# A change to a kernel

A Trainium2 kernel in raw Bass. Each change is traced through the code before it is run; then its result is given, and at the end why.

## The inputs

From the reference program:

~~~python
kernel_name = 'mk_gnn_preln_d2_gnn_r32_a006a5'
~~~

The reference program's inputs, by name, type and shape:

~~~text
x: float32 [3125, 64]
src: int32 [103125]
dst: int32 [103125]
edge_attr_32: float32 [103125, 32]
L0_gnn_W_att: float32 [4, 64, 64]
L0_gnn_a_src: float32 [4, 64]
L0_gnn_a_dst: float32 [4, 64]
L0_gnn_W_g: float32 [64, 64]
L0_gnn_b_g: float32 [64]
L0_gnn_W_w: float32 [128, 64]
L0_gnn_b_w: float32 [64]
L1_gnn_W1: float32 [5, 64, 128]
L1_gnn_b1: float32 [5, 128]
L1_gnn_W2: float32 [5, 128, 64]
L1_gnn_b2: float32 [5, 64]
L1_gnn_We1: float32 [5, 32, 64]
L1_gnn_be1: float32 [5, 64]
L1_gnn_We2: float32 [5, 64, 64]
L1_gnn_be2: float32 [5, 64]
L1_gnn_res_w: float32 [5]
L1_gnn_dot_scale: float32 [5]
L1_gnn_ln_g: float32 [5, 64]
L1_gnn_ln_b: float32 [5, 64]
~~~

## The kernel

This version passes the check below. Parts that the changes do not touch are left out, as marked.

~~~python
from contextlib import ExitStack
import numpy as np
import concourse.bass as bass
from concourse import mybir
from concourse.alu_op_type import AluOpType as ALU
ACT = mybir.ActivationFunctionType
AX = mybir.AxisListType
F32 = mybir.dt.float32
BF16 = mybir.dt.bfloat16
F16 = mybir.dt.float16
I32 = mybir.dt.int32
P = 128
N, F, E, ED = 3125, 64, 103125, 32
H, L = 4, 5
F2 = 2 * F
K = 8
SL = 4
T = -(-E // (P * K)) * K
EP = P * T
CH = T // K
LOOPS = CH // SL - 1
FULL = LOOPS * SL
LAST = E - (P - 1) * T
ON_ACT = 4
KPE = (2, 3)
KMAX = max(KPE)
WIDE = sum(KPE) * P
PE_COLS = CH * KMAX
PIECES = 4
NJ = 25
NJA = 20
HOT = 2 * NJA * WIDE // 2
PAIRS = (5 * CH + 1) // 2
LH = 1
K1 = 2
T0 = T // 2
NQ = N // NJ
GJ = 5
NG = NJ // GJ
W1R = F + H
W2R = 2 * F + 1
WH = F + 1
WG = F + H * WH
BIG = 1.0e38
MID = N // 2
NEG = 0.2
LEAK = 0.1
EPS = 1e-5
# ... lines 49 to 51 left out
CN = C_B1 + 1
CE = P
CW = CN + CE
CE1 = 2 * P
class Steps:
    def __init__(self, eng, sem, base=0):
        self.eng, self.sem, self.base, self.n = eng, sem, base, 0
    def done(self, ins):
        self.n += 1
        ins.then_inc(self.sem, 1)
        return self.n
    def wait(self, n):
        self.eng.wait_ge(self.sem, self.base + n)
    def then(self, ins):
        self.wait(self.done(ins))
def build(nc, x, src, dst, attr, W_att, a_src, a_dst, W_g, b_g, W_w, b_w, W1, b1, W2, b2, We1, be1, We2, be2,
          res_w, dot_scale, ln_g, ln_b, out):
    ctx = ExitStack()
    with ctx:
        def sb(name, shape, dt=F32):
            return ctx.enter_context(nc.sbuf_tensor(name, shape, dt))
        def sem(name):
            return ctx.enter_context(nc.semaphore(name))
        def dram(name, shape, dt=F32):
            return nc.dram_tensor(name, shape, dt, kind="Internal").ap()
# ... lines 77 to 90 left out
        mask = sb("mask", [P, T])
# ... lines 92 to 137 left out
        msg2 = stage[:, 0:2 * K * WG].rearrange("p (b k w) -> p b k w", b=2, k=K)
        run2 = stage[:, 2 * K * WG:].rearrange("p (b k w) -> p b k w", b=2, k=K)
# ... lines 140 to 142 left out
        after = 2 * K * WG
# ... lines 144 to 148 left out
        be1_c = sb("be1_c", [P, L])
# ... lines 150 to 165 left out
        used = [HOT - NJ * WG]
        def part(width):
            used[0] += width
            return stage[:, used[0] - width:used[0]]
# ... lines 170 to 237 left out
        psum = ctx.enter_context(nc.psum_tensor("psum", [P, 8, 512], F32))
# ... lines 239 to 262 left out
        hopcopy, msg_steps, gat_steps = sem("hopcopy"), sem("msg_steps"), sem("gat_steps")
# ... lines 264 to 274 left out
        at_ps, at_sb, ya_ps, ya_sb, e_ready, edge_steps = (sem(n) for n in (
            "at_ps", "at_sb", "ya_ps", "ya_sb", "e_ready", "edge_steps"))
        e1_zero, e1_in, bc_used = sem("e1_zero"), sem("e1_in"), sem("bc_used")
        be_leak_set, ya_z = sem("be_leak_set"), sem("ya_z")
# ... lines 279 to 294 left out
        def chunk_rows(rows, c, width):
            return rows[0:EP, :].rearrange("(p t) w -> p t w", p=P)[:, bass.ds(c * K, K), 0:width]
        def uses(s, n=SL):
            return len(range(s, CH, n))
        def node_rows(table):
            return table.rearrange("(q j) w -> q j w", j=NJ)
        def hot_at(pair, j):
            b = pair % 2
            return hot_a[:, b, j, :] if j < NJA else hot_b[b][:, j - NJA, :]
        def msgg(n):
            return psum[:, n % 2, :].rearrange("p (f k) -> p f k", k=K)
        def found(n):
            b = n % 2
            return psum[:, 4 + b:6 + b, :].rearrange("p b n -> p (b n)").rearrange("p (m n) -> p m n", n=2 * P)[:, 0:KPE[b], 0:3 * F]
        def found1(c):
            return psum[:, 3 + 3 * (c % 2), 0:K1 * 3 * W1R].rearrange("p (m n) -> p m n", n=3 * W1R)
        def halves(g):
            return (g + 1) * LH if g < CH else CH * LH + (g - CH + 1) * (L - LH)
        def ya(n):
            return psum[:, n % 3 if n < CH * LH else (n - CH * LH) % (L - LH), :]
        def nth(g, i):
            return halves(g - 1) + i
        def pass_of(g):
            return (0, g, attr_nat, attr_c, act_ring1[:, g % 2], e1_hop, 0, LH) if g < CH else \
                (1, g - CH, attr2_nat, attr2_c, act_ring2[:, (g - CH) % 2], e1_gat, LH, L - LH)
        def tail_at(g):
            return psum[0:NQ, (4, 5, 6, 1, 4)[g], 0:GJ * F]
        def sum_done(n):
            return 5 * n + 1
        def msg_done(n):
            return 5 * n + 2
        def carry_done(n):
            return 5 * n + 3
        def run_done(n):
            return 5 * n + 5
        def grp(g):
            return slice(g * GJ, (g + 1) * GJ)
        block = ctx.enter_context(nc.Block())
        @block.sync
        def _(sp):
            sp.dma_start(xin[:, :, :], x.rearrange("(q j) f -> q j f", j=NJ)).then_inc(x_in, 16)
            sp.dma_start(watt[:, :, :], W_att.rearrange("h i o -> i h o")).then_inc(att_in, 16)
            with nc.allow_non_contiguous_dma(reason="two vectors of 256 elements"):
                sp.dma_start(avec[:, 0, :], a_src.rearrange("h o -> o h")).then_inc(att_in, 16)
                sp.dma_start(avec[:, 1, :], a_dst.rearrange("h o -> o h")).then_inc(att_in, 16)
            sp.wait_ge(pads_set, 3)
            for to, of in ((src_i, src), (dst_i, dst)):
                sp.dma_start(to[0:P - 1, :], of[0:(P - 1) * T].rearrange("(p t) -> p t", p=P - 1))\
                    .then_inc(edges_in, 16)
                sp.dma_start(to[P - 1:P, 0:LAST], of[(P - 1) * T:E].rearrange("(p t) -> p t", p=1))\
                    .then_inc(edges_in, 16)
            with nc.allow_non_contiguous_dma(reason="first edge of each row"):
                sp.dma_start(next_i[0:P - 2, :], dst[T:(P - 1) * T].rearrange("(p t) -> p t", t=T)[:, 0:1]).then_inc(edges_in, 16)
                sp.dma_start(next_i[P - 2:P - 1, :], dst[(P - 1) * T:(P - 1) * T + 1].rearrange("(p t) -> p t", p=1))\
# ... lines 349 to 360 left out
            for a in range(2):
                sp.dma_start(half[:, a, :], zeros[:, :]).then_inc(ed_zeroed, 16)
            for rows, width in ((rows1, F), (rows2, WG), (rowsg, F)):
                sp.dma_start(rows[EP:EP + 1, :], zeros[0:1, 0:width]).then_inc(ed_zeroed, 16)
# ... lines 365 to 385 left out
            with nc.allow_non_contiguous_dma(reason="bias vectors"):
# ... lines 387 to 391 left out
                for q in range(2):
                    sp.dma_start(be1_c[q * F:(q + 1) * F, :], be1.rearrange("l d -> d l")).then_inc(e1_in, 16)
            def store_acts(g):
                a, c, _, _, ring, _, l0, layers = pass_of(g)
                for i in range(layers):
                    sp.wait_ge(ya_sb, nth(g, i) + 1)
                    sp.dma_start(acts[l0 + i, c, :, :], ring[:, i, :]).then_inc(act_out[a][c % 2], 16)
            def load_nat(g):
                _, c, nat, _, _, _, _, _ = pass_of(g)
                b = g % 2
                to = nat[:, b, :].rearrange("p (k d) -> p k d", d=ED)
                if g >= 2:
                    sp.wait_ge(at_ps, g - 1)
                most = attr[0:(P - 1) * T, :].rearrange("(p t) d -> p t d", p=P - 1)[:, c * K:(c + 1) * K, :]
                for lo, hi in ((0, P - 16), (P - 16, P - 1)):
                    sp.dma_start(to[lo:hi, :, :], most[lo:hi, :, :]).then_inc(nat_in[b], 16)
                last_rows = attr_last[c * K:(c + 1) * K, :].rearrange("(p k) d -> p k d", p=1)
                sp.dma_start(to[P - 1:P, :, :], last_rows).then_inc(nat_in[b], 16)
            def load_cols1(pair):
                if pair >= 2:
                    sp.wait_ge(hot1_done, pair - 1)
                for d in range(2):
                    at = (2 * pair + d) % CH * KMAX
                    of = pe_src[at + KMAX - K1:at + KMAX, :].rearrange("m e -> (m e)")
                    sp.dma_start(src_row1[:, pair % 2, d * K1 * P:(d + 1) * K1 * P], of.partition_broadcast(NQ))\
                        .then_inc(src1_in[pair % 2], 16)
            sp.wait_ge(pe_src_out, 48)
            sp.wait_ge(bc_used, 2)
# ... lines 420 to 425 left out
            for c in range(CH):
                if c % 2 == 0 and c + 4 <= CH:
                    load_cols1((c + 4) // 2)
                if c + 2 < CH:
# ... lines 430 to 432 left out
                sp.dma_start(chunk_rows(rows1, c, F), run1[:, c % SL, :, :]).then_inc(rows1_out[c % SL], 16)
            load_nat(CH)
            load_nat(CH + 1)
            for g in range(NG):
                sp.wait_ge(t2_ready, g + 1)
                if g == 0:
                    sp.wait_ge(t2h_ready, 1)
                sp.dma_start(node_rows(table2)[:, grp(g), :], t2[:, grp(g), :]).then_inc(t2_out, 16)
            sp.wait_ge(ed_scattered, NJ * 16)
            sp.wait_ge(cross_sb, NJ)
            sp.dma_start(sm_a, ed_edges[0:EP, :].rearrange("(p t) h -> p t h", p=P)).then_inc(edx_in, 16)
            load_nat(CH + 2)
            store_acts(CH)
            for c in range(CH):
                if c + 3 < CH:
                    load_nat(CH + c + 3)
                if c + 1 < CH:
                    store_acts(CH + c + 1)
                sp.wait_ge(gat_steps, (c + 3) * K)
                sp.dma_start(chunk_rows(rows2, c, WG), run2[:, c % 2, :, :]).then_inc(rows2_out[c % 2], 16)
            sp.wait_ge(zero_set, 1)
            loads = [(pack[0:F, :, C_W1:C_W1 + F2], W1.rearrange("l d m -> d l m")),
                     (pack[F:P, :, C_W1:C_W1 + F2], W1.rearrange("l d m -> d l m")),
                     (pack[:, :, C_W2:C_W2 + F], W2.rearrange("l m d -> m l d")),
                     (pack[:, :, C_B1], b1.rearrange("l m -> m l"))]
            for q in range(2):
                loads.append((pack[q * F:(q + 1) * F, :, CN + q * F:CN + (q + 1) * F], We2.rearrange("l d e -> d l e")))
            assert len(loads) == N_PACK
            with nc.allow_non_contiguous_dma(reason="bias vectors"):
                for to, of in loads:
                    sp.dma_start(to, of).then_inc(pack_in, 16)
            def load_edges(l, c):
                n = l * CH + c
                s = n % SL
                if n >= SL:
                    sp.wait_ge(e_ready, n - SL + 1)
                sp.dma_start(act_in[:, s, :], acts[l, c, :, :]).then_inc(act_ready[s], 16)
                if n % 2 == 0:
                    if n >= SL:
                        sp.wait_ge(hot_done, n // 2 - 1)
                    for d in range(2):
                        at = (n + d) % CH * KMAX
                        of = pe_src[at + KMAX - KPE[d]:at + KMAX, :].rearrange("m e -> (m e)")
                        sp.dma_start(src_row[:, n // 2 % 2, d * KPE[0] * P:(d * KPE[0] + KPE[d]) * P],
                                     of.partition_broadcast(NQ)).then_inc(src_in[n // 2 % 2], 16)
            def store_g(l, c):
                n = l * CH + c
                sp.wait_ge(rows_ready, n + 1)
                sp.dma_start(chunk_rows(rowsg, c, F), run1[:, n % SL, :, :]).then_inc(rowsg_out[n % SL], 16)
            def store_table(l):
                for g in range(NG):
                    sp.wait_ge(h_sb, l * NG + (g + 1))
                    sp.dma_start(node_rows(tableh)[:, grp(g), :], hsb[:, grp(g), :]).then_inc(table_out, 16)
            for a, layers in ((0, LH), (1, L - LH)):
                for b in range(2):
                    sp.wait_ge(act_out[a][b], 16 * layers * uses(b, 2))
            sp.wait_ge(pe_src_out, 48)
            sp.wait_ge(x_ready, NG)
# ... lines 491 to 506 left out
        def _(pool):
            def settle():
                pool.sem_inc(passed[0], 1)
# ... lines 510 to 530 left out
            pool.iota(node_id[:, :], [[1, NJ]], base=-MID, channel_multiplier=NJ,
                      allow_small_or_imprecise_dtypes=True).then_inc(node_id_set, 1)
            pool.iota(q_row[:, :], [[NJ, NQ]], base=0, channel_multiplier=0,
                      allow_small_or_imprecise_dtypes=True).then_inc(consts_set, 1)
            pool.iota(j_row[:, :], [[1, NJ]], base=0, channel_multiplier=0,
                      allow_small_or_imprecise_dtypes=True).then_inc(consts_set, 1)
            pool.iota(dst16[:, T:T + 1], [[0, 1]], base=0, channel_multiplier=1,
                      allow_small_or_imprecise_dtypes=True).then_inc(consts_set, 1)
            pool.iota(bound[:, :], [[T, P]], base=T, channel_multiplier=0,
                      allow_small_or_imprecise_dtypes=True).then_inc(consts_set, 1)
            pool.iota(spare[:, :], [[1, NJ]], base=EP, channel_multiplier=NJ,
                      allow_small_or_imprecise_dtypes=True).then_inc(consts_set, 1)
            pool.memset(ones[:, :], 1.0).then_inc(consts_set, 1)
            pool.memset(t2[:, :, 2 * F:], 1.0).then_inc(consts_set, 1)
            pool.memset(run1[:, SL - 1, K - 1, :], 0.0).then_inc(consts_set, 1)
            pool.memset(run2[:, 1, K - 1, :], 0.0).then_inc(consts_set, 1)
            pool.memset(be_rows[:, :, :], 0.0).then_inc(consts_set, 1)
            pool.memset(ones16[:, :], 1.0).then_inc(consts_set, 1)
            pool.memset(last_i[:, :], EP).then_inc(consts_set, 1)
            pool.iota(slot_i[:, :], [[1, NJ]], base=EP, channel_multiplier=NJ).then_inc(consts_set, 1)
            def gather_chunk(c, s, table, ring, ready, cols):
                for k in range(cols):
                    pool.indirect_dma_start(ring[:, s, k, :], None, table,
                                            bass.IndirectOffsetOnAxis(ap=src_i[:, c * K + k:c * K + k + 1], axis=0))\
                        .then_inc(ready[s], 16)
            def gather_nodes(rows, to, arrived):
                for j in range(NJ):
                    pool.indirect_dma_start(to[:, j, :], None, rows,
                                            bass.IndirectOffsetOnAxis(ap=last_i[:, j:j + 1], axis=0))\
                        .then_inc(arrived[j // GJ], 16)
# ... lines 561 to 581 left out
            pool.indirect_dma_start(ed0[:, :], None, ed_nodes,
                                    bass.IndirectOffsetOnAxis(ap=dst_i[:, 0:1], axis=0)).then_inc(ed0_in, 16)
            pool.wait_ge(t2_out, NG * 16)
            settle()
# ... lines 586 to 593 left out
            for b in range(2):
                pool.wait_ge(act_out[1][b], 16 * (L - LH) * uses(b, 2))
            settle()
            gather_nodes(rows2, agg2_all, agg_in)
# ... lines 598 to 612 left out
        def es_group(act, copy, g):
            act.wait_ge(h0_T, g + 1)
            copy(hT[:, :, :], psum[0:F, 2:4, :].rearrange("p b n -> p (b n)")[:, 0:GJ * P]
                 .rearrange("p (k n) -> p k n", n=P)[:, :, 0:NQ]).then_inc(h0_Tsb, 1)
            act.wait_ge(es_ps, g + 1)
            scores = psum[0:NQ, 1, 64:64 + GJ * 2 * H].rearrange("q (k h) -> q k h", k=GJ)
            copy(t1[:, grp(g), F:F + H], scores[:, :, 0:H]).then_inc(es_sb, 1)
            copy(ed_sb[:, grp(g), :], scores[:, :, H:2 * H]).then_inc(es_sb, 1)
        @block.scalar
        def _(act):
            copy = nc.scalar.copy
            def settle():
                act.sem_inc(passed[2], 1)
            def ln_sqrt(g):
                return nc.scalar.activation(st_std[:, g % 2, :], st_var[:, g % 2, :], ACT.Sqrt, scale=1.0 / F, bias=eps_f[:, 0:1])
            act.wait_ge(early_set, 2)
            for g in range(NG):
# ... lines 630 to 636 left out
                if g == NG - 1:
                    act.wait_ge(src_T_ps, 1)
                    copy(src_T[:, 0:2, :], psum[:, 6, 0:2 * P].rearrange("p (i e) -> p i e", i=2))
                    copy(src_T[0:PE_COLS - 2 * P, 2, :], psum[0:PE_COLS - 2 * P, 6, 2 * P:3 * P]).then_inc(src_T_sb, 1)
                es_group(act, copy, g)
            copy(t2[:, :, F:2 * F], t1[:, :, 0:F]).then_inc(t2h_ready, 1)
            act.wait_ge(weights_in, N_WEIGHTS * 16)
            act.wait_ge(consts_set, N_CONSTS)
            def copy_attr(g):
                _, _, _, to, _, _, _, _ = pass_of(g)
                act.wait_ge(at_ps, g + 1)
                if g >= 2:
                    act.wait_ge(ya_ps, halves(g - 2))
                    settle()
                copy(to[:, g % 2, :], psum[:, 4 + g % 2, 0:2 * P]).then_inc(at_sb, 1)
            def leaked(g):
                a, c, _, _, ring, _, l0, layers = pass_of(g)
                for i in range(layers):
                    act.wait_ge(ya_ps, nth(g, i) + 1)
                    if c >= 2:
                        act.wait_ge(act_out[a][c % 2], 16 * layers * (c // 2))
                        settle()
                    nc.scalar.activation(ring[:, i, :], ya(nth(g, i)), ACT.Identity,
                                         bias=be_leak[:, l0 + i:l0 + i + 1], scale=LEAK).then_inc(ya_z, 1)
            act.wait_ge(e1_in, 160)
            nc.scalar.mul(be_leak[:, :], be1_c[:, :], LEAK).then_inc(be_leak_set, 1)
            act.wait_ge(be_leak_set, 1)
            copy_attr(0)
            for c in range(CH):
                if c + 1 < CH:
                    copy_attr(c + 1)
                leaked(c)
                act.wait_ge(g1_ready[c % SL], 16 * (K - K1) * (c // SL + 1))
                act.wait_ge(sum1_done, c + 1)
                settle()
                copy(es_w[:, c * K:(c + 1) * K, :], gather1[:, c % SL, :, F:F + H]).then_inc(es_done, 1)
            for j in range(NJ):
                act.wait_ge(cross_T, j + 1)
                copy(cross[:, j, :], psum[:, 2 + j % 2, 0:NQ]).then_inc(cross_sb, 1)
            copy_attr(CH)
            act.wait_ge(wgT_ps, 1)
            copy(wgT[:, :], psum[0:F, 6, 0:F]).then_inc(wgT_sb, 1)
            act.wait_ge(fold_ps, 1)
            nc.scalar.mul(fold[:, 0:2, :], psum[:, 7, 0:2 * F].rearrange("p (c f) -> p c f", c=2), 1.0 / H).then_inc(fold_sb, 1)
            copy(fold[0:F, 2, :], psum[0:F, 7, 2 * F:3 * F]).then_inc(fold_sb, 1)
            copy(fold_b[:, :], psum[0:1, 7, 3 * F:4 * F]).then_inc(fold_sb, 1)
            act.wait_ge(w_arg, 1)
            nc.scalar.activation(es_w[:, :, :], es_w[:, :, :], ACT.Exp).then_inc(w_ready, 1)
            def messages(c, s, n):
                act.wait_ge(g2_ready[s], n * (16 * K))
                act.wait_ge(gat_steps, (c + 1) * K)
                settle()
                for k in range(ON_ACT):
                    for h in range(H):
                        weight = es_w[:, bass.ds(c * K + k, 1), h]
                        nc.scalar.activation(msg2[:, s % 2, k, F + h * WH:F + (h + 1) * WH], gather2[:, s, k, F:W2R],
                                             ACT.Copy, scale=weight)
                copy(msg2[:, s % 2, :, 0:F], gather2[:, s, :, 0:F]).then_inc(hopcopy, 1)
                if c + 2 < CH:
                    copy_attr(CH + c + 2)
                if c + 1 < CH:
                    leaked(CH + c + 1)
            copy_attr(CH + 1)
            leaked(CH)
            act.wait_ge(w_ready, 1)
            for i in range(LOOPS):
                for s in range(SL):
                    messages(i * SL + s, s, i + 1)
            for c in range(FULL, CH):
                messages(c, c % SL, c // SL + 1)
            for j in range(NJ):
                act.wait_ge(aT_ps, j + 1)
                copy(aT[:, j % 2, 0:2, :], psum[:, 5 + j % 2, 0:2 * P].rearrange("p (c q) -> p c q", c=2)[:, :, 0:NQ])
                copy(aT[0:F, j % 2, 2, :], psum[0:F, 5 + j % 2, 2 * P:2 * P + NQ]).then_inc(aT_sb, 1)
                if j >= GJ and j % GJ == 3:
                    act.wait_ge(ln_var, NG + j // GJ)
                    ln_sqrt(j // GJ - 1).then_inc(ln_std, 1)
            def node_weights(l):
                copy(cur_n[:, :], pack[:, bass.ds(l, 1), 0:CN].rearrange("p a c -> p (a c)")).then_inc(cur_n_ready, 1)
            def edge_weights(l):
                copy(cur[:, :], pack[:, bass.ds(l, 1), CN:].rearrange("p a c -> p (a c)")).then_inc(cur_ready, 1)
                copy(cur_be[:, :], be_parts[:, bass.ds(l, 1), :].rearrange("p a f -> p (a f)")).then_inc(cur_ready, 1)
            def copy_xT(l, g):
                act.wait_ge(xT_ps, l * NG + (g + 1))
                copy(xT[:, 0:2, :], psum[:, 0, 0:2 * P].rearrange("p (m n) -> p m n", n=P)[:, :, 0:NQ])
                copy(xT[0:F, 2, :], psum[0:F, 0, 2 * P:2 * P + NQ]).then_inc(xT_sb, 1)
            def biased(l, g):
                act.wait_ge(y_ps, l * NG + (g + 1))
                b = g % 2 if l == 0 else 0
                for u in range(2):
                    of = psum[:, 2 + 3 * b + u, 0:(3 - u) * P].rearrange("p (m n) -> p m n", n=P)[:, :, 0:NQ]
                    ins = nc.scalar.activation(z2[b][:, u::2, :], of, ACT.Identity, bias=cur_n[:, C_B1:C_B1 + 1])
                ins.then_inc(z_sb, 1)
            def edge_acts(l):
                def spread_mask(c):
                    n = l * CH + c
                    if n >= 2:
                        act.wait_ge(edge_steps, run_done(n - 2))
                    of = mask[:, c * K + 1:(c + 1) * K].unsqueeze(1).to_broadcast([P, F, K - 1])
                    copy(mask_x[:, n % 2, :, 1:K], of).then_inc(mask_set, 1)
                def by_rows(c):
                    n = l * CH + c
                    s = n % SL
                    act.wait_ge(edge_steps, run_done(n))
                    if n >= SL:
                        act.wait_ge(rowsg_out[s], 16 * (n // SL))
                        settle()
                    copy(run1[:, s, :, :], run_t[:, n % 2, :, :].rearrange("p f k -> p k f")).then_inc(rows_ready, 1)
# ... lines 745 to 786 left out
        def _(pe):
            mm = nc.tensor.matmul
            def settle():
                pe.sem_inc(passed[1], 1)
# ... lines 791 to 801 left out
            def transpose_group(x_tile, bank, signal):
                for k in range(GJ):
                    ins = nc.tensor.transpose(psum[0:F, bank + k // 4, (k % 4) * P:(k % 4) * P + NQ],
                                              x_tile[:, k, :], ident[0:NQ, 0:NQ])
                ins.then_inc(signal, 1)
# ... lines 807 to 809 left out
            for g in range(NG):
# ... lines 811 to 819 left out
                for k in range(GJ):
                    ins = mm(psum[0:NQ, 1, 64 + k * 2 * H:64 + (k + 1) * 2 * H], hT[:, k, :], vvec[:, :],
                             start=True, stop=True)
                ins.then_inc(es_ps, 1)
                if g + 1 < NG:
# ... lines 825 to 827 left out
            for a in range(2):
                ins = mm(psum[:, 0, a * P:(a + 1) * P], ones[:, :], diag[:, a, :], start=True, stop=True)
            ins.then_inc(bc_ready, 1)
            def rows_of(i):
                j, a = i // 2, i % 2
                pe.wait_ge(row_hot_set, j + 1)
                if i:
                    pe.wait_ge(counted, i)
                mm(psum[0:NQ, 7, 0:T0 + a], row_hot[:, j % 2, :], dst16[:, a * T0:(a + 1) * T0 + a], start=True, stop=True)\
                    .then_inc(count_ps, 1)
            def transpose_attr(g):
                _, _, nat, _, _, _, _, _ = pass_of(g)
                b = g % 2
                pe.wait_ge(nat_in[b], 48 * (g // 2 + 1))
                if g >= 2:
                    pe.wait_ge(at_sb, g - 1)
                settle()
                for u in range(2):
                    ins = nc.tensor.transpose(psum[:, 4 + b, u * P:(u + 1) * P], nat[:, b, u * P:(u + 1) * P], ident[:, :])
                ins.then_inc(at_ps, 1)
            def first_halves(g):
                _, _, _, of, _, e1, _, layers = pass_of(g)
                pe.wait_ge(at_sb, g + 1)
                settle()
                for i in range(layers):
                    n = nth(g, i)
                    ahead = 3 if n < CH * LH else L - LH
                    if n >= ahead:
                        pe.wait_ge(ya_sb, n - ahead + 1)
                        settle()
                    for u in range(2):
                        ins = mm(ya(n)[:, u * 2 * P:(u + 1) * 2 * P], e1[:, i, u * P:(u + 1) * P], of[:, g % 2, :],
                                 start=True, stop=True)
                    ins.then_inc(ya_ps, 1)
            def look_up1(c):
                pe.wait_ge(hot1_done, c // 2 + 1)
                if c >= 2:
                    pe.wait_ge(sum1_done, c - 1)
                settle()
                for m in range(K1):
                    at = (c % 2 * K1 + m) * P
                    for j in range(NJ):
                        ins = mm(found1(c)[:, m, :], hot1[c // 2 % 2 * NJ + j][:, at:at + P],
                                 parts1[:, j, :, :].rearrange("q a w -> q (a w)"), start=(j == 0), stop=(j == NJ - 1))
                ins.then_inc(found1_ps, 1)
            pe.wait_ge(bc_used, 2)
            pe.wait_ge(e1_in, 160)
            pe.wait_ge(src_T_sb, 1)
            pe.wait_ge(parts1_ready, NG)
            transpose_attr(0)
            look_up1(0)
            for c in range(CH):
                if c + 1 < CH:
# ... lines 881 to 886 left out
                elif c == 2 * NJ + 1:
                    pe.wait_ge(incl_ready, 1)
                    mm(psum[0:NQ, 7, 0:1], shift[0:NQ, 0:NQ], incl[:, NJ - 1:NJ], start=True, stop=True).then_inc(before_ps, 1)
            pe.wait_ge(at_sb, CH)
            pe.wait_ge(ya_sb, CH * LH)
            pe.wait_ge(crossq_ready, 1)
            for j in range(NJ):
# ... lines 894 to 896 left out
            def tails_group(g, tail, ready, used, base):
                if g == NG - 1:
                    pe.wait_ge(used, base + 1)
                    settle()
                for k in range(GJ):
                    ins = mm(tail_at(g)[:, k * F:(k + 1) * F], cross[:, g * GJ + k, :], tail, start=True, stop=True)
                ins.then_inc(ready, 1)
            def tails(tail, ready, used, base):
                for g in range(NG):
                    tails_group(g, tail, ready, used, base)
            for a in range(2):
                pe.wait_ge(diag4_ready, a + 1)
                mm(psum[:, a, :], ones[:, :], diag4[:, :, :].rearrange("p h n -> p (h n)"),
                   start=True, stop=True).then_inc(bc4_ready, 1)
            pe.wait_ge(cross_sb, NJ)
            pe.wait_ge(hop_steps, CH * K)
# ... lines 913 to 915 left out
            pe.wait_ge(c1_used, NG)
            transpose_attr(CH)
            pe.wait_ge(weights_in, N_WEIGHTS * 16)
            nc.tensor.transpose(psum[0:F, 6, 0:F], wg_sb[:, :], ident[0:F, 0:F]).then_inc(wgT_ps, 1)
            for c in range(2):
                mm(psum[:, 7, c * F:(c + 1) * F], wattT[:, 2 * c:2 * c + 2, :].rearrange("o h i -> o (h i)"), ww_sb[:, 0, :],
                   start=True, stop=True)
            mm(psum[0:1, 7, 3 * F:4 * F], ones[0:1, 0:1], bw_row[0:1, :], start=True, stop=False)
            mm(psum[0:1, 7, 3 * F:4 * F], bg_col[:, :], ww_sb[:, 1, :], start=False, stop=True)
            pe.wait_ge(wgT_sb, 1)
            mm(psum[0:F, 7, 2 * F:3 * F], wgT[:, :], ww_sb[:, 1, :], start=True, stop=True).then_inc(fold_ps, 1)
            pe.wait_ge(w_arg, 1)
            for c in range(CH):
                if c + 1 < CH:
                    transpose_attr(CH + c + 1)
                first_halves(CH + c)
            pe.wait_ge(ya_sb, halves(2 * CH - 1))
            pe.wait_ge(at_sb, 2 * CH)
            pe.wait_ge(gat_steps, (CH + 2) * K)
            settle()
            pe.wait_ge(fold_sb, 3)
            mm(psum[0:NQ, 7, 0:F], ones[0:1, 0:NQ], fold_b[0:1, :], start=True, stop=True).then_inc(fold_ps, 1)
            tail2 = run2[:, (CH - 1) % 2, K - 1, :]
            def tails2(g):
                if g:
                    pe.wait_ge(c2_used, g)
                for k in range(GJ):
                    ins = mm(psum[0:NQ, k, 0:WG], cross[:, g * GJ + k, :], tail2, start=True, stop=True)
                ins.then_inc(c2_ready, 1)
            tails2(0)
            for i in range(NJ + 1):
                if i < NJ:
                    if i % GJ == 0:
                        if i // GJ + 1 < NG:
                            tails2(i // GJ + 1)
                        pe.wait_ge(cat2_ready, i // GJ + 1)
                    if i >= 2:
                        pe.wait_ge(aT_sb, i - 1)
                    for c in range(3):
                        w = P if c < 2 else F
                        ins = nc.tensor.transpose(psum[0:w, 5 + i % 2, c * P:c * P + NQ],
                                                  cat2[:, i // GJ % 2, i % GJ, c * P:c * P + w], ident[0:NQ, 0:NQ])
                    ins.then_inc(aT_ps, 1)
                if i:
                    j = i - 1
                    g, k = j // GJ, j % GJ
                    if k == 0:
                        pe.wait_ge(fold_sb, 4)
                    if k == 0 and g:
                        pe.wait_ge(x1_used, g)
                    o = psum[0:NQ, 7, k * F:(k + 1) * F]
# ... lines 967 to 972 left out
            def transpose_x(l, g):
                pe.wait_ge(x_ready, l * NG + (g + 1))
                settle()
                for m in range(3):
                    of = xg[:, g * GJ + 2 * m:min(g * GJ + 2 * m + 2, (g + 1) * GJ), :].rearrange("q k f -> q (k f)")
                    w = of.shape[-1]
                    ins = nc.tensor.transpose(psum[0:w, 0, m * P:m * P + NQ], of, ident[0:NQ, 0:NQ])
                ins.then_inc(xT_ps, 1)
            def first_product(l, g, banks):
                pe.wait_ge(xT_sb, l * NG + (g + 1))
                settle()
                for k in range(GJ):
                    half = slice(k % 2 * F, k % 2 * F + F)
                    ins = mm(psum[:, banks + k % 2, k // 2 * P:k // 2 * P + NQ], cur_n[half, C_W1:C_W1 + F2], xT[half, k // 2, :],
                             start=True, stop=True)
                ins.then_inc(y_ps, 1)
            def second_product(l, g, of):
                pe.wait_ge(y_sb, l * NG + (g + 1))
                if g:
                    pe.wait_ge(h_sb, l * NG + g)
                settle()
                for k in range(GJ):
                    ins = mm(psum[0:NQ, 7, k * F:(k + 1) * F], of[:, k, :], cur_n[:, C_W2:C_W2 + F], start=True, stop=True)
                ins.then_inc(h_ps, 1)
            def node_mlp_first():
                pe.wait_ge(cur_n_ready, 1)
                settle()
                pe.wait_ge(x1_used, NG)
                transpose_x(0, 0)
                for g in range(NG + 1):
                    if g < NG:
                        first_product(0, g, 2 + g % 2 * 3)
                    if g + 1 < NG:
                        transpose_x(0, g + 1)
                    if g:
                        second_product(0, g - 1, yp2[(g - 1) % 2])
            def node_mlp(l, tail):
                pe.wait_ge(cur_n_ready, l + 1)
                settle()
                for g in range(NG):
                    transpose_x(l, g)
                    first_product(l, g, 2)
                    if g == 0:
                        tails_group(NG - 1, tail, cg_ready, cg_used, (l - 1) * NG)
                    second_product(l, g, yp)
# ... lines 1018 to 1054 left out
            def tail_g(l):
                return run1[:, (l * CH + CH - 1) % SL, K - 1, :]
# ... lines 1057 to 1065 left out
        def _(dve):
# ... lines 1067 to 1070 left out
            def per_node(v, g, width=F):
                return v[:, grp(g)].unsqueeze(2).to_broadcast([NQ, GJ, width])
            def centred(xs, g):
                return stt(cen[:, g % 2, :, :], xs, float(F), st_sum[:, g % 2, :].unsqueeze(2).to_broadcast([NQ, GJ, F]),
                           ALU.mult, ALU.subtract)
            def square_sum(st, n, g):
                st.wait(n)
                st.then(tt(sq[:, :, :], cen[:, g % 2, :, :], cen[:, g % 2, :, :], ALU.mult))
                nc.vector.tensor_reduce(st_var[:, g % 2, :], sq[:, :, :], AX.X, ALU.add).then_inc(ln_var, 1)
            def norm_relu(st, xs, g, to, n_std, signal):
                front, back = g < NG, g > 0
# ... lines 1082 to 1107 left out
            st.then(tt(mask[:, 1:T], dst_f[:, 1:T], dst_f[:, 0:T - 1], ALU.is_equal))
            st.done(ts(pen[:, 0:T], mask[:, :], 1.0, BIG, ALU.subtract, ALU.mult))
            st.done(ts(pen_first[:, :], dst_f[:, :], dst_f[:, 0:1], 1.0, ALU.is_equal, ALU.subtract))
            st.then(ts(pen_last[:, :], dst_f[:, :], dst_f[:, T - 1:T], 1.0, ALU.is_equal, ALU.subtract))
# ... lines 1112 to 1123 left out
            ts(pen_m[:, 0, :], psum[:, 0, 0:P], dst_f[:, 0:1], None, ALU.is_equal).then_inc(bc_used, 1)
            ts(pen_m[:, 1, :], psum[:, 0, P:2 * P], dst_f[:, T - 1:T], None, ALU.is_equal).then_inc(bc_used, 1)
            dve.wait_ge(bc_used, 2)
            st.done(tt(pen_m[:, 0, :], pen_m[:, 0, :], below[:, :], ALU.mult))
            st.then(tt(pen_m[:, 1, :], pen_m[:, 1, :], above[:, :], ALU.mult))
            st.then(ts(pen_m[:, :, :], pen_m[:, :, :], 1.0, BIG, ALU.subtract, ALU.mult))
            def running_sums(to, c, rows, steps, n, between):
                prev = run1[:, (to - 1) % SL, K - 1, :]
                for k in range(K):
                    stt(run1[:, to, k, :], prev, mask[:, bass.ds(c * K + k, 1)], rows[:, k, :], ALU.mult, ALU.add)\
                        .then_inc(steps, 1)
                    prev = run1[:, to, k, :]
                    between(k)
                    dve.wait_ge(steps, n + (k + 1))
            def leaky_edges(g, i):
                _, _, _, _, ring, _, l0, _ = pass_of(g)
                n = nth(g, i)
                dve.wait_ge(ya_z, n + 1)
                stt(ring[:, i, :], ya(n), be1_c[:, l0 + i:l0 + i + 1], ring[:, i, :],
                    ALU.add, ALU.max).then_inc(ya_sb, 1)
            def one_hot1(pair, j0, j1):
                b = pair % 2
                if j0 == 0:
                    dve.wait_ge(src1_in[b], 32 * (pair // 2 + 1))
                for j in range(j0, j1):
                    ins = ts(hot1[b * NJ + j], src_row1[:, b, :], node_id[:, j:j + 1], None, ALU.is_equal)
                if j1 == NJ:
                    ins.then_inc(hot1_done, 1)
            def rows_from(j):
                ts(from_head[:, :], q_row[:, :], head_j[:, 0, j:j + 1], None, ALU.is_ge).then_inc(from_head_set, 1)
            def rows_between(j):
                dve.wait_ge(from_head_set, j + 1)
                stt(row_hot[:, j % 2, :], q_row[:, :], head_j[:, 1, j:j + 1], from_head[:, :], ALU.is_lt, ALU.mult)\
                    .then_inc(row_hot_set, 1)
            def count_rows(i):
                j, a = i // 2, i % 2
                dve.wait_ge(count_ps, i + 1)
                ins = stt(up_to[:, :], psum[0:NQ, 7, 0:T0], node_id[:, j:j + 1], ones[0:NQ, 0:1].to_broadcast([NQ, T0]),
                          ALU.is_le, ALU.mult, accum_out=count[:, a, j:j + 1])
                if a:
                    ins = nc.vector.tensor_copy(row_of[:, j:j + 1], psum[0:NQ, 7, T0:T0 + 1])
                ins.then_inc(counted, 1)
            def ends_of_nodes():
                dve.wait_ge(counted, 2 * NJ)
                st.then(stt(incl, row_of[:, :], float(T), count[:, 0, :], ALU.mult, ALU.add))
                tt(incl, incl, count[:, 1, :], ALU.add).then_inc(incl_ready, 1)
            def node_numbers():
                dve.wait_ge(incl_ready, 1)
# ... lines 1172 to 1177 left out
                st.then(tt(lastc, lastc, nonempty, ALU.mult))
                ts(last_i[0:NQ, :], lastc, float(EP), None, ALU.add).then_inc(last_ready, 1)
                st.then(tt(first, last, deg, ALU.subtract))
                st.done(ts(first, first, 1.0, None, ALU.add))
# ... lines 1182 to 1249 left out
            for b in range(2):
                dve.wait_ge(act_out[0][b], 16 * LH * uses(b, 2))
            for h in range(H):
                st.done(nc.vector.tensor_tensor_scan(highest[:, :, h], pen[:, 0:T], es_w[:, :, h], 0.0, ALU.add, ALU.max))
# ... lines 1254 to 1262 left out
            for a in range(2):
                dve.wait_ge(bc4_ready, a + 1)
                tt(reached, psum[:, a, :].rearrange("p (h n) -> p h n", h=H),
                   pen_m[:, a, :].unsqueeze(1).to_broadcast([P, H, P]), ALU.add).then_inc(bc4_used, 1)
                dve.wait_ge(bc4_used, a + 1)
                st.then(nc.vector.tensor_reduce(carry[:, a, :], reached, AX.X, ALU.max))
# ... lines 1269 to 1272 left out
            for g in range(NG):
                dve.wait_ge(agg_in[g], GJ * 16)
                dve.wait_ge(c1_ready, g + 1)
                tt(agg[:, grp(g), :], agg[:, grp(g), :], tail_at(g).rearrange("q (k f) -> q k f", f=F),
                   ALU.add).then_inc(c1_used, 1)
                dve.wait_ge(c1_used, g + 1)
                tt(t2[:, grp(g), 0:F], agg[:, grp(g), :], per_node(cmean, g), ALU.mult).then_inc(t2_ready, 1)
# ... lines 1280 to 1282 left out
            for h in range(H):
                st.done(nc.vector.tensor_tensor_scan(sm_b[:, :, h], mask[:, :], sm_a[:, :, h], 0.0, ALU.mult, ALU.add))
            st.wait(st.n)
            scores = (es_w[:, :, :], highest)
            n = [st.done(tt(v, v, sm_b, ALU.add)) for v in scores]
            for v, m in zip(scores, n):
                st.wait(m)
                v = v.rearrange("p t h -> p (t h)")
                m = st.done(stt(v, v, NEG, v, ALU.mult, ALU.max))
            st.wait(m)
            tt(es_w[:, :, :], es_w[:, :, :], highest, ALU.subtract).then_inc(w_arg, 1)
            dve.wait_ge(w_ready, 1)
            def weigh(c, s, k):
                return tt(msg2[:, s % 2, k, F:WG].rearrange("p (h w) -> p h w", h=H),
                          gather2[:, s, k, F:W2R].unsqueeze(1).to_broadcast([P, H, WH]),
                          es_w[:, bass.ds(c * K + k, 1), :].rearrange("p a h -> p (a h)").unsqueeze(2)
                          .to_broadcast([P, H, WH]), ALU.mult)
            ON_DVE = K - ON_ACT
            def gat_chunk(c, s, n1):
                s1 = (s + 1) % SL
                dve.wait_ge(hopcopy, c + 1)
                if c >= 2:
                    dve.wait_ge(rows2_out[c % 2], 16 * (c // 2))
                dve.wait_ge(msg_steps, (c + 1) * ON_DVE)
                prev = run2[:, (s - 1) % 2, K - 1, :]
                for k in range(K):
                    stt(run2[:, s % 2, k, :], prev, mask[:, bass.ds(c * K + k, 1)], msg2[:, s % 2, k, :],
                        ALU.mult, ALU.add).then_inc(gat_steps, 1)
                    prev = run2[:, s % 2, k, :]
                    if c + 1 < CH and 3 <= k < 3 + L - LH:
                        leaky_edges(CH + c + 1, k - 3)
                    if n1 is not None and k >= ON_ACT:
                        if k == ON_ACT:
                            dve.wait_ge(g2_ready[s1], n1 * (16 * K))
                        weigh(c + 1, s1, k).then_inc(msg_steps, 1)
                    dve.wait_ge(gat_steps, (c + 2) * K + (k + 1))
            for i in range(L - LH):
                leaky_edges(CH, i)
            dve.sem_inc(gat_steps, 2 * K)
            dve.wait_ge(g2_ready[0], 16 * K)
            for k in range(ON_ACT, K):
                weigh(0, 0, k).then_inc(msg_steps, 1)
            for i in range(LOOPS):
                for s in range(SL):
                    gat_chunk(i * SL + s, s, i + (1 + (s + 1) // SL))
            for c in range(FULL, CH):
                gat_chunk(c, c % SL, (c + 1) // SL + 1 if c + 1 < CH else None)
            def gat_nodes(g):
                dve.wait_ge(agg_in[g], 2 * GJ * 16)
                dve.wait_ge(c2_ready, g + 1)
                tt(agg2[:, grp(g), :], agg2[:, grp(g), :], psum[0:NQ, 0:GJ, 0:WG], ALU.add).then_inc(c2_used, 1)
                dve.wait_ge(c2_used, g + 1)
                heads = agg2[:, grp(g), F:WG].rearrange("q j (h w) -> q j h w", h=H)
                st.then(ts(recd[:, :, :], heads[:, :, :, F], 1e-16, None, ALU.max))
                st.then(nc.vector.reciprocal(recd[:, :, :], recd[:, :, :]))
                c2 = cat2[:, g % 2, :, :]
                if g >= 2:
# ... lines 1340 to 1344 left out
            def residual(g):
                dve.wait_ge(x1_ps, g + 1)
                tt(x1[:, grp(g), :], xin[:, grp(g), :], psum[0:NQ, 7, 0:GJ * F].rearrange("q (k f) -> q k f", f=F),
                   ALU.add).then_inc(x1_used, 1)
                dve.wait_ge(x1_used, g + 1)
            dve.wait_ge(fold_ps, 2)
            tt(xin[:, :, :], xin[:, :, :], psum[0:NQ, 7, 0:F].unsqueeze(1).to_broadcast([NQ, NJ, F]), ALU.add).then_inc(fold_sb, 1)
            dve.wait_ge(fold_sb, 4)
            for g in range(NG + 1):
# ... lines 1354 to 1358 left out
            norm_relu(st, x1, NG, xg, 2 * NG, x_ready)
            def one_hot(pair, j0, j1):
                b = pair % 2
                if j0 == 0:
                    dve.wait_ge(src_in[b], 32 * (pair // 2 + 1))
                for j in range(j0, j1):
                    ins = ts(hot_at(pair, j), src_row[:, b, :], node_id[:, j:j + 1], None, ALU.is_equal)
                if j1 == NJ:
                    ins.then_inc(hot_done, 1)
            def split_h(st, l):
                dve.wait_ge(h_sb, l * NG + NG)
                st.then(nc.vector.tensor_copy(parts[:, :, 0, :], hsb[:, :, :]))
                st.then(tt(agg[:, :, :], hsb[:, :, :], parts[:, :, 0, :], ALU.subtract))
                st.then(nc.vector.tensor_copy(parts[:, :, 1, :], agg[:, :, :]))
                tt(parts[:, :, 2, :], agg[:, :, :], parts[:, :, 1, :], ALU.subtract).then_inc(parts_ready, 1)
            def leaky(l, g):
                dve.wait_ge(z_sb, l * NG + (g + 1))
                b = g % 2 if l == 0 else 0
                stt(yp2[b], z2[b], LEAK, z2[b], ALU.mult, ALU.max).then_inc(y_sb, 1)
            def add_b2(l, g):
                dve.wait_ge(h_ps, l * NG + (g + 1))
                tt(hsb[:, grp(g), :], psum[0:NQ, 7, 0:GJ * F].rearrange("q (k f) -> q k f", f=F),
                   b2_rows[:, bass.ds(l, 1), :].to_broadcast([NQ, GJ, F]), ALU.add).then_inc(h_sb, 1)
            def edge_sums(l, gs):
                gs.then(nc.vector.tensor_copy(cur_ln[:, :], lnp[:, bass.ds(l, 1), :].rearrange("q a c -> q (a c)")))
                gs.then(tt(cur_ln[:, 2 * F:2 * F + 1], cur_ln[:, 2 * F:2 * F + 1], cur_ln[:, 2 * F + 1:2 * F + 2], ALU.mult))
                dve.sem_inc(passed[3], 1)
                def edge_chunk(c):
                    n = l * CH + c
                    s, b = n % SL, n % 2
                    def piece(i, late=False):
                        at = (1 - b) * PIECES + i
                        if (n + 3) // 2 < PAIRS and late == (c == CH - 1):
                            one_hot((n + 3) // 2, NJ * at // (2 * PIECES), NJ * (at + 1) // (2 * PIECES))
                    dve.wait_ge(found_ps, n + 1)
                    nc.vector.tensor_reduce(gatherg[:, s, K - KPE[b]:, :], found(n).rearrange("p m (a f) -> p m f a", a=3),
                                            AX.X, ALU.add).then_inc(edge_steps, 1)
                    piece(0)
                    dve.wait_ge(edge_steps, sum_done(n))
# ... lines 1398 to 1427 left out
            def node_norm(l, gs, more):
                for g in range(NG + 1):
# ... lines 1430 to 1457 left out
                    if back:
                        gs.wait(m)
                        tt(xg[:, grp(g - 1), :], cen[:, b, :, :], cur_ln[:, F:2 * F].unsqueeze(1).to_broadcast([NQ, GJ, F]),
                           ALU.add).then_inc(x_ready, 1)
                    if front:
                        square_sum(gs, n, g)
# ... lines 1464 to 1492 left out
            dve.wait_ge(x_ready, (L + 1) * NG)
            tt(xin[:, :, :], x1[:, :, :], xg[:, :, :], ALU.add).then_inc(out_ready, 1)
    return nc
N_WEIGHTS = 3 + 1 + 4 + 4
N_PACK = 4 + 2
N_CONSTS = 22
N_BE = 6
N_GINE_STEPS = 2 + NG * (4 + 3) + 3
def kernel(x, src, dst, edge_attr_32, **weights):
# ... lines 1502 to 1509 left out
    for i, a in enumerate(ordered):
        a = np.ascontiguousarray(a)
        arrays[f"in_{i}_dram"] = a
        args.append(nc.dram_tensor(f"in_{i}_dram", a.shape, mybir.dt.from_np(a.dtype), kind="ExternalInput").ap())
    out = nc.dram_tensor("out_dram", (N, F), F32, kind="ExternalOutput").ap()
# ... lines 1515 to 1517 left out
~~~

## The check

Each version is built for the chip and then run in the instruction-level simulator with its race detector on. The run must end, and the outputs must be finite and agree with the reference within bounds. A version can fail by a data race, a semaphore race, a deadlock, NaN or inf, wrong values, a read of memory that it has not written, or a refusal by the build. The simulator fills memory that was never written with NaN and refuses most reads of bytes that still belong to an earlier tile.

## Change 1, to the kernel above

~~~diff
--- before.py
+++ after.py
@@ -311,7 +311,13 @@
         def halves(g):
             return (g + 1) * LH if g < CH else CH * LH + (g - CH + 1) * (L - LH)
         def ya(n):
-            return psum[:, n % 3 if n < CH * LH else (n - CH * LH) % (L - LH), :]
+            if n < CH * LH:
+                return psum[:, n % 3, :].rearrange("p (u n) -> p u n", u=2)
+            m = n - CH * LH
+            pair = m // 2 % 2
+            return psum[:, 2 * pair:2 * pair + 2, m % 2 * 2 * P:(m % 2 + 1) * 2 * P]
+        def in_halves(v):
+            return v.rearrange("p (u n) -> p u n", u=2)
         def nth(g, i):
             return halves(g - 1) + i
         def pass_of(g):
@@ -448,7 +454,7 @@
                     load_nat(CH + c + 3)
                 if c + 1 < CH:
                     store_acts(CH + c + 1)
-                sp.wait_ge(gat_steps, (c + 3) * K)
+                sp.wait_ge(gat_steps, 2 * (c + 3) * K)
                 sp.dma_start(chunk_rows(rows2, c, WG), run2[:, c % 2, :, :]).then_inc(rows2_out[c % 2], 16)
             sp.wait_ge(zero_set, 1)
             loads = [(pack[0:F, :, C_W1:C_W1 + F2], W1.rearrange("l d m -> d l m")),
@@ -652,11 +658,11 @@
             def leaked(g):
                 a, c, _, _, ring, _, l0, layers = pass_of(g)
                 for i in range(layers):
-                    act.wait_ge(ya_ps, nth(g, i) + 1)
+                    act.wait_ge(ya_ps, nth(g, i) + (1 if a == 0 else 2 - i % 2))
                     if c >= 2:
                         act.wait_ge(act_out[a][c % 2], 16 * layers * (c // 2))
                         settle()
-                    nc.scalar.activation(ring[:, i, :], ya(nth(g, i)), ACT.Identity,
+                    nc.scalar.activation(in_halves(ring[:, i, :]), ya(nth(g, i)), ACT.Identity,
                                          bias=be_leak[:, l0 + i:l0 + i + 1], scale=LEAK).then_inc(ya_z, 1)
             act.wait_ge(e1_in, 160)
             nc.scalar.mul(be_leak[:, :], be1_c[:, :], LEAK).then_inc(be_leak_set, 1)
@@ -684,7 +690,7 @@
             nc.scalar.activation(es_w[:, :, :], es_w[:, :, :], ACT.Exp).then_inc(w_ready, 1)
             def messages(c, s, n):
                 act.wait_ge(g2_ready[s], n * (16 * K))
-                act.wait_ge(gat_steps, (c + 1) * K)
+                act.wait_ge(gat_steps, 2 * (c + 1) * K)
                 settle()
                 for k in range(ON_ACT):
                     for h in range(H):
@@ -849,16 +855,27 @@
                 _, _, _, of, _, e1, _, layers = pass_of(g)
                 pe.wait_ge(at_sb, g + 1)
                 settle()
-                for i in range(layers):
-                    n = nth(g, i)
-                    ahead = 3 if n < CH * LH else L - LH
-                    if n >= ahead:
-                        pe.wait_ge(ya_sb, n - ahead + 1)
+                if layers == 1:
+                    n = nth(g, 0)
+                    if n >= 3:
+                        pe.wait_ge(ya_sb, n - 2)
                         settle()
                     for u in range(2):
-                        ins = mm(ya(n)[:, u * 2 * P:(u + 1) * 2 * P], e1[:, i, u * P:(u + 1) * P], of[:, g % 2, :],
-                                 start=True, stop=True)
+                        ins = mm(ya(n)[:, u, :], e1[:, 0, u * P:(u + 1) * P], of[:, g % 2, :], start=True, stop=True)
                     ins.then_inc(ya_ps, 1)
+                    return
+                for i in range(0, layers, 2):
+                    n = nth(g, i)
+                    if n >= 4:
+                        pe.wait_ge(ya_sb, n - 2)
+                        settle()
+                    for d in range(2):
+                        for u in range(2):
+                            half = slice(u * F, (u + 1) * F)
+                            ins = mm(ya(n + d)[:, u, :], e1[half, i + d, u * P:(u + 1) * P], of[half, g % 2, :],
+                                     start=True, stop=True)
+                            if d:
+                                ins.then_inc(ya_ps, 1)
             def look_up1(c):
                 pe.wait_ge(hot1_done, c // 2 + 1)
                 if c >= 2:
@@ -931,7 +948,7 @@
                 first_halves(CH + c)
             pe.wait_ge(ya_sb, halves(2 * CH - 1))
             pe.wait_ge(at_sb, 2 * CH)
-            pe.wait_ge(gat_steps, (CH + 2) * K)
+            pe.wait_ge(gat_steps, 2 * (CH + 2) * K)
             settle()
             pe.wait_ge(fold_sb, 3)
             mm(psum[0:NQ, 7, 0:F], ones[0:1, 0:NQ], fold_b[0:1, :], start=True, stop=True).then_inc(fold_ps, 1)
@@ -1139,7 +1156,7 @@
                 _, _, _, _, ring, _, l0, _ = pass_of(g)
                 n = nth(g, i)
                 dve.wait_ge(ya_z, n + 1)
-                stt(ring[:, i, :], ya(n), be1_c[:, l0 + i:l0 + i + 1], ring[:, i, :],
+                stt(in_halves(ring[:, i, :]), ya(n), be1_c[:, l0 + i:l0 + i + 1], in_halves(ring[:, i, :]),
                     ALU.add, ALU.max).then_inc(ya_sb, 1)
             def one_hot1(pair, j0, j1):
                 b = pair % 2
@@ -1306,8 +1323,11 @@
                 dve.wait_ge(msg_steps, (c + 1) * ON_DVE)
                 prev = run2[:, (s - 1) % 2, K - 1, :]
                 for k in range(K):
-                    stt(run2[:, s % 2, k, :], prev, mask[:, bass.ds(c * K + k, 1)], msg2[:, s % 2, k, :],
-                        ALU.mult, ALU.add).then_inc(gat_steps, 1)
+                    for d in range(2):
+                        part = slice(d * WG // 2, (d + 1) * WG // 2)
+                        dve.wait_ge(gat_steps, 2 * ((c + 2) * K + k) - 1 + d)
+                        stt(run2[:, s % 2, k, part], prev[:, part], mask[:, bass.ds(c * K + k, 1)], msg2[:, s % 2, k, part],
+                            ALU.mult, ALU.add).then_inc(gat_steps, 1)
                     prev = run2[:, s % 2, k, :]
                     if c + 1 < CH and 3 <= k < 3 + L - LH:
                         leaky_edges(CH + c + 1, k - 3)
@@ -1315,10 +1335,9 @@
                         if k == ON_ACT:
                             dve.wait_ge(g2_ready[s1], n1 * (16 * K))
                         weigh(c + 1, s1, k).then_inc(msg_steps, 1)
-                    dve.wait_ge(gat_steps, (c + 2) * K + (k + 1))
             for i in range(L - LH):
                 leaky_edges(CH, i)
-            dve.sem_inc(gat_steps, 2 * K)
+            dve.sem_inc(gat_steps, 4 * K)
             dve.wait_ge(g2_ready[0], 16 * K)
             for k in range(ON_ACT, K):
                 weigh(0, 0, k).then_inc(msg_steps, 1)
~~~

### Trace

1. The hunks in order.
- `ya(n)`: the hop pass keeps bank n%3, viewed as [P,2,256]. The GAT pass puts m = n-CH in banks 2·pair and 2·pair+1, column half m%2. `in_halves` is new.
- SP store: the wait on `gat_steps` doubles.
- ACT `leaked`: the `ya_ps` wait becomes `2 - i % 2` in GAT, with a two-dimensional ring view. `messages`: the wait doubles.
- PE `first_halves`: GAT works in pairs, with 64-row operands and two increments per pair. The tail wait doubles.
- DVE `leaky_edges`: views. `gat_chunk`: each scan step is split into two column parts, waits move in front, the trailing wait goes, and the preset becomes 4K.

2. Constants: T = 101·8 = 808, CH = 101, K = 8, L-LH = 4, WG = 64 + 4·65 = 324. `d*WG//2` gives 0, 162, 324, so the two parts cover the row exactly. The local `part` hides the outer function only inside `gat_chunk`, which does not call it.

3. Indices of `ya`. For g = CH+c, `nth` gives CH+4c+i, so m = 4c+i. Layers 0 and 1 use banks 0 and 1, layers 2 and 3 use banks 2 and 3. The slice `psum[:, 2*pair:2*pair+2, ...]` is [P,2,256], and `in_halves(ring[:, i, :])` is [P,2,256] with the same u order as the old `u*2*P` columns. Shapes agree at ACT and DVE, and DVE has one PSUM tensor input, the other being the SBUF ring.

4. Does contracting 64 rows lose terms? `nat` is [P, 8·32] and each transpose gives 128 rows = 4 edges × 32. Output block u holds two edges × 64 features, as `be1_c` filled in two blocks of F indicates. If `e1_gat` is block diagonal, columns u·P need rows 64u to 64u+63, which is `half`. The fill of `e1_gat` lies in left-out lines; `e1_zero` and the shapes fit a zeroed block matrix, and 32-row blocks are the only layout these shapes allow for a per-edge product.

5. Do two row tiles write one bank? The Trainium skill's PSUM page says different row tiles may not write one bank at once. Here u = 0 uses rows 0-63 and only even banks; u = 1 uses rows 64-127 and only odd banks. For m = 0,1 the order is bank 0, bank 1, bank 0, bank 1. Both writers of bank 0 are the same row tile, so the collision does not arise. `start=True` of d = 1 clears bits over the bank, but the d = 0 group is already complete and its data stays.

6. `ya_ps` counts. Both increments of a pair sit on d = 1. Entering GAT the count is 101. Pair (101,102) raises it to 102 and 103. ACT i = 0 waits 101+2 = 103 and i = 1 waits 102+1 = 103, so it reads after both banks are finished with d = 1. Matmuls complete in program order by the skill's TensorE page, so d = 0 is covered too. The last group ends at `halves(201)` = 505 = 101+404. `copy_attr` waits on whole groups and remains exact.

7. Reuse of banks. Pair m = 4 (n = 105) waits `ya_sb >= 103`, meaning m = 0 and 1 were consumed by DVE, whose reads follow ACT through `ya_z`. At m = 0, hop results 99 and 100 were in banks 0 and 1; `pe.wait_ge(ya_sb, CH * LH)` covers them. The `bc4` reads of banks 0 and 1 precede `w_arg`, which PE awaits. The cross reads of banks 2 and 3 are closed by `cross_sb`. The later `tails2` writes follow `ya_sb` = 505.

8. Could the pair wait close a cycle? The second pair of group c waits for CH+4c, hence for all of group c-1. The old wait for i = 3 was n-4+1, also CH+4c. ACT's `copy_attr(CH+c+2)` needs group c computed; DVE consumed group c-1 during chunk c-2. ACT i = 0 needs only the first pair, which needs layers 0 and 1 of the previous group. There is no cycle.

9. `gat_steps`, first trip: the preset is 32. Chunk 0, k = 0 waits 31, then 32: both are met. k = 1 starts with 34 increments issued: d = 0 waits 33 (the prior left part), d = 1 waits 34 (the prior right part). Each right-part wait follows the exact bytes it reads, since increments come from one FIFO engine. Middle: chunk 50, k = 3 has X = 419, waits 837 and 838. Last: X = 823, waits 1645 and 1646, ending at 1648 = 2·103·8, PE's value.

10. What did the removed trailing wait also protect? `weigh(c+1)` at k ≥ 4 writes the msg2 half read by chunk c-1; chunk c's k = 0 right-part wait, 2(c+2)K, already includes all of chunk c-1. The next chunk's `prev` is guarded by its own leading waits. SP waits 2(c+3)K, all 16 increments of chunk c. ACT `messages(2)` waits 48 = 32+16, chunk 0 finished. The run2 slot is guarded by `rows2_out`. After the last chunk, `gat_nodes` waits on `agg_in`, reached through stores that wait for the final count.

11. Which left-out lines might still wait on an old `gat_steps` value? Pool lines 586 to 593 feed `gather2` and are unseen. They are not guessed at; printed readers of `gather2` signal `hopcopy` and `msg_steps`.

12. ACT against DVE in one bank. After ACT i = 0 raises `ya_z`, DVE reads m = 0 in banks 0 and 1 while ACT may read m = 1 there at the other columns. Previously each m had its own bank. No printed wait orders these two reads. The skill's PSUM page counts read against read in one bank and quadrant as a collision on the chip. The columns are disjoint and neither writes PSUM, so there is no data dependence; whether the simulator's detector reports such a pair is not settled by the code. This stays open as a real risk.

13. Weighing: counts, shapes, bank reuse and part-wise waits close. The one possible failure is B, from step 12. PE writes are kept clear of readers by `2 - i % 2` and `ya_sb, n - 2`, the riskiest write-side access. The likelier forecast is a pass, with the ACT and DVE reads of a shared bank as the main doubt.

Verdict before the run: it passes the check (chance of passing: 62 in 100).

### Result

The version failed with a data race.

~~~text
PsumBankConflict: PSUM bank conflict (core 0): DVE READ(psum) and the earlier Activation READ(psum) both use PSUM bank 0, partitions 0-31, and nothing orders them: the earlier instruction is Activation instruction #363 and engine DVE is only synchronized with Activation instructions through #362.
Prior Instruction I-21519 : ACT Activation wait:S[ya_ps]>=103 out=[dt.float32@arena_set+512:[[18468, 128], [1, 512]]] in=[dt.float32@psum_set+256:[[4096, 128], [512, 2], [1, 256]], dt.float32@be_leak_set+2:[[5, 128], [1, 1]], 0.1, 0] func=ActivationFunctionType.Identity  update:S[ya_z]++1
Current Instruction I-79813 : DVE TensorScalarPtr wait:S[ya_z]>=102 out=[dt.float32@arena_set:[[18468, 128], [1, 512]]] in=[dt.float32@psum_set:[[4096, 128], [512, 2], [1, 256]], dt.float32@be1_c_set+1:[[5, 128], [1, 1]], dt.float32@arena_set:[[18468, 128], [1, 512]]] op0=AluOpType.add reverse0=False op1=AluOpType.max reverse1=False apply_transpose=False is_tensor_scalar_addr=False is_scalar_tensor_tensor=True is_tensor_tensor_scan=False negate_second_output=False  update:S[ya_sb]++1
~~~

## Trying a fix

Step 12 found it: DVE's `ya_z` >= 102 covers Activation #362 only, while #363, reading m = 1 at psum+256, shares bank 0 with DVE's m = 0. The even layer has to wait for 103, so both ACT reads of the pair come first; every GAT pair needs this.

~~~diff
--- before.py
+++ after.py
@@ -1156,5 +1156,5 @@
                 _, _, _, _, ring, _, l0, _ = pass_of(g)
                 n = nth(g, i)
-                dve.wait_ge(ya_z, n + 1)
+                dve.wait_ge(ya_z, n + (1 if g < CH else 2 - i % 2))
                 stt(in_halves(ring[:, i, :]), ya(n), be1_c[:, l0 + i:l0 + i + 1], in_halves(ring[:, i, :]),
                     ALU.add, ALU.max).then_inc(ya_sb, 1)
~~~

DVE now reads a pair's banks only after both ACT reads. The next ACT reads there follow PE's `ya_sb` wait. ACT's second read of a pair waits for `ya_ps` and `act_out`, never for DVE's first, so no cycle arises, and the last wait is 505, the final `ya_z` count. What remains is a fault that the first hid: the left-out fill of `e1_gat`, or an unseen wait on `gat_steps`. A pass is likelier. Chance of passing: 80 in 100.

The patched version passed the check.

The run confirms that ordering DVE's even layer behind both ACT reads removes the conflict, and that the rest of the change passes the check; the patched version was not run on a chip. This cures the fault: all GAT pairs go through the mended line, and the hop pass keeps its wait. It gives up one overlap, DVE's even layer with ACT's odd one, and keeps the packed banks and the split scan steps.

## Why change 1 failed

The rule is on the Trainium skill's PSUM page: two engines in one bank × quadrant at once collide, reads against reads and disjoint columns included. Before the change each GAT layer of a group had its own bank, `(n - CH * LH) % (L - LH)`, so neighbouring layers did not meet, and one `ya_z` increment per layer was enough order.

On a chip the two reads collide if they overlap in time: the page measured ScalarE-read with VectorE-read giving error 1004 and mostly wrong data for colliding readers. This kernel was not run there.

The trace in hindsight. Step 12 found the exact pair: "No printed wait orders these two reads." It then left open the point that decided the run: "whether the simulator's detector reports such a pair is not settled by the code". The check's list names no bank conflict, but it includes a race detector and a data race, the heading under which this result was given. The page that the step cites already counts such reads as a collision, so the lack of a data dependence was no ground for hope.

Step 13 then ranked an unordered pair as a doubt and forecast a pass. Step 6 asked only whether PE had finished with a bank, not who else reads it. Its counts, and those of steps 7, 9 and 10, hold on a recount, and the patched version passed with all of them unchanged.

To carry over. When a change packs results that had their own PSUM banks into shared ones, check every pair of accesses by two different engines among TensorE, ScalarE and VectorE to each bank and quadrant for an ordering wait, reads against reads and disjoint columns included.
